# A change to a kernel

A Trainium2 kernel in Tile. Each change is traced through the code before it is run; then its result is given, and at the end why.

## The inputs

From the reference program:

~~~python
kernel_name = 'mk_xattn_ffn_d2_seqx_r4_b32a1e'
~~~

The reference program's inputs, by name, type and shape:

~~~text
x: float32 [32, 128, 256]
ctx_1024: float32 [32, 128, 256]
mask_BxSxS2_ik1: int32 [32, 128, 128]
L0_ffn_w_gate: float32 [768, 256]
L0_ffn_w_up: float32 [768, 256]
L0_ffn_w_down: float32 [256, 768]
L1_xattn_Wq: float32 [256, 1024]
L1_xattn_bq: float32 [1024]
L1_xattn_Wk: float32 [256, 1024]
L1_xattn_bk: float32 [1024]
L1_xattn_Wv: float32 [256, 1024]
L1_xattn_bv: float32 [1024]
L1_xattn_Wo: float32 [1024, 256]
L1_xattn_bo: float32 [256]
L1_xattn_ln_gamma: float32 [256]
L1_xattn_ln_beta: float32 [256]
L1_ffn_W1: float32 [8, 256, 1024]
L1_ffn_b1: float32 [8, 1024]
L1_ffn_W2: float32 [8, 1024, 256]
L1_ffn_b2: float32 [8, 256]
L1_ffn_Wr: float32 [256, 8]
L1_ffn_br: float32 [8]
~~~

## The kernel

This version passes the check below. Parts that the changes do not touch are left out, as marked.

~~~python
from contextlib import ExitStack
import concourse.bass as bass
import concourse.tile as tile
from concourse import bass_isa, mybir
from concourse.masks import make_identity
from concourse._compat import with_exitstack
F32 = mybir.dt.float32
F16 = mybir.dt.float16
I32 = mybir.dt.int32
U32 = mybir.dt.uint32
I16 = mybir.dt.int16
U16 = mybir.dt.uint16
AF = mybir.ActivationFunctionType
ALU = mybir.AluOpType
AX = mybir.AxisListType
PSUM = bass.MemoryType.PSUM
DRAM = bass.MemoryType.DRAM
P = 128
# ... lines 19 to 22 left out
def bc(ap, axis, n):
    u = ap.unsqueeze(axis)
    shape = list(u.shape)
    shape[axis] = n
    return u.to_broadcast(shape)
@with_exitstack
def tile_xattn_ffn_d2(
    ctx: ExitStack,
# ... lines 31 to 47 left out
    w1b,
    w2,
# ... lines 50 to 53 left out
):
    nc = tc.nc
    B, S, D = x.shape
    KD = D // P
    H0 = 16
    HD0 = D // H0
    I0 = w_gate.shape[0]
    M0 = I0 // P
    HD1 = 64
    D1 = H0 * HD1
    M1 = D1 // P
    E = b2.shape[0]
    FF = 1024
    MF = FF // P
# ... lines 68 to 74 stand in the diff
    ct_d = dram.tile([B, P, KD, P], F32, name="ct_d")
    W = 2 * D
    rows_d = dram.tile([B * P, W], F32, name="rows_d")
    TB = 512
    NT = B * P // TB
    HM = M0 // 2
    u_d = dram.tile([NT * 2, P, HM * TB], F32, name="u_d")
    NC = E * B
    toks_d = dram.tile([NC * P, 1], F32, name="toks_d")
    kacc_d = dram.tile([E, D], F32, name="kacc_d")
    NF = 10
    G = 2
    TG = G * P
    v_d = dram.tile([NF * G, P, D1], F32, name="v_d")
    const = ctx.enter_context(tc.tile_pool(name="const", bufs=1, side="left"))
    small = ctx.enter_context(tc.tile_pool(name="small", bufs=4, side="left"))
    ident = const.tile([P, P], F32, name="ident")
    make_identity(nc, ident)
# ... lines 93 to 95 left out
    lt = const.tile([P, E, MF, E], F32, name="lt")
    def ln_stats(tiles, n, tag):
        mv = small.tile([P, n, 2], F32, tag=f"mv{tag}", name=f"mv{tag}")
        for i, t in enumerate(tiles):
# ... lines 100 to 107 left out
    def ln_apply(dst, src, mv, rstd, i):
        nc.vector.tensor_scalar(
            dst, src, mv[:, i, 0:1], rstd[:, i : i + 1], ALU.subtract, ALU.mult
        )
    def global_absmax(parts, name):
        m = const.tile([P, 1], F32, name=f"m_{name}")
        nc.vector.tensor_reduce(m, parts, AX.X, ALU.max)
# ... lines 115 to 117 left out
    def scale_of(g, factor, name):
        s = const.tile([P, 1], F32, name=f"s_{name}")
        nc.vector.tensor_scalar(s, g, factor / QMAX, TINY, ALU.mult, ALU.max)
# ... lines 121 to 123 left out
    wdp = tc.tile_pool(name="wd", bufs=1, side="left")
    wdT = wdp.__enter__().tile([P, M0, D], F32, name="wdT")
    wpool = tc.tile_pool(name="w0", bufs=1, side="right")
# ... lines 127 to 129 left out
    xqp = tc.tile_pool(name="xqp", bufs=1, side="right")
    xqT = xqp.__enter__().tile([P, KD, B * P], F32, name="xqT")
    xn1p = tc.tile_pool(name="xn1p", bufs=1, side="right")
# ... lines 133 to 138 left out
    w2ap = tc.tile_pool(name="w2a", bufs=2, side="left")
# ... lines 140 to 142 left out
    rb1 = w2a.tile([P, E, MF], F32, name="rb1", bufs=1)
    other = w2a.tile([P, E, E], F32, name="other", bufs=1)
    w2es = {}
    def load_w2(e, pool):
        w2es[e] = pool.tile([P, MF, D], F32, tag="w2e", name="w2e")
        nc.sync.dma_start(
            out=w2es[e], in_=w2[e * P : (e + 1) * P, :].rearrange("p (c d) -> p c d", d=D)
        )
    def unrouted(ps, e, c, first, last):
        nc.tensor.matmul(
            ps[:E, :D], lhsT=lt[:, e, c, :], rhs=w2es[e][:, c, :], start=first, stop=last,
        )
    with (
        tc.tile_pool(name="aone", bufs=1, side="left") as one,
        tc.tile_pool(name="aload", bufs=3, side="left") as ld,
        tc.tile_pool(name="awork", bufs=2, side="left") as wk_,
        tc.tile_pool(name="a_sc", bufs=2, space=PSUM) as psc,
        tc.tile_pool(name="a_pt", bufs=2, space=PSUM) as ppt,
        tc.tile_pool(name="a_o", bufs=1, space=PSUM) as po,
        tc.tile_pool(name="a_tr", bufs=1, space=PSUM) as ptr,
    ):
        amax_x = one.tile([P, B], F32, name="amax_x")
        LG = 4
        HQ = 4
        HV = 2 * HD0
        def load(g):
            xg = ld.tile([P, LG, D], F32, tag="xg", name="xg")
            cg = ld.tile([P, LG, D], F32, tag="cg", name="cg")
            mg = ld.tile([P, LG, P], I32, tag="mg", name="mg", bufs=2)
# ... lines 172 to 196 left out
        nc.gpsimd.affine_select(
            out=bmask8, in_=bmask8, pattern=[[-HD0, hpc]], compare_op=ALU.is_ge,
            fill=0.0, base=0, channel_multiplier=1,
        )
        nc.gpsimd.affine_select(
            out=bmask8, in_=bmask8, pattern=[[HD0, hpc]], compare_op=ALU.is_ge,
            fill=0.0, base=HD0 - 1, channel_multiplier=-1,
        )
        bmask = one.tile([P, HQ], F32, name="bmask")
        nc.gpsimd.tensor_tensor(bmask, bmask8[:, :HQ], bmask8[:, HQ:], ALU.add)
        neg16 = one.tile([P, P], F16, name="neg16")
        nc.vector.tensor_scalar_mul(neg16, ident, -10000.0)
        NV = 4
        vaugs = [one.tile([P, H0, HV], F32, name=f"vaug{n}") for n in range(NV)]
        def lpbq(w, dst, name):
# ... lines 212 to 216 left out
            sc = small.tile([P, a * nb], F32, tag="wsc", name=f"wsc_{name}")
# ... lines 218 to 222 left out
            def scales(p):
                nc.vector.tensor_reduce(
                    sc[:, p], flat[:, p], AX.X, ALU.max, apply_absolute_value=True
# ... lines 226 to 236 left out
                ps = ppt.tile([P, 4, P], F32, tag="pt", name="ps_w")
# ... lines 238 to 286 left out
        def turn(b):
            t = tiles[b]
            t["tr"] = ptr.tile([P, 4, P], F32, tag="tr", name="tr")
            for k in range(KD):
                ks = slice(k * P, (k + 1) * P)
                nc.tensor.transpose(t["tr"][:, k, :], t["xn"][:, ks], ident)
                nc.tensor.transpose(t["tr"][:, KD + k, :], of(b, "c")[:, ks], ident)
# ... lines 294 to 330 left out
        def exps(n):
            u = units[n]
            u["pr"] = wk_.tile([P, hpc, P], F32, tag="pr", name="pr")
            for r in range(2):
                for j in range(HQ):
                    nc.scalar.activation(
                        u["pr"][:, r * HQ + j, :], u["scs"][r][:, j, :], AF.Exp,
                        bias=u["nmax"][:, r, j : j + 1],
                    )
        def transposes(n):
            u = units[n]
            u["prT"] = wk_.tile([P, hpc, P], F32, tag="prT", name="prT")
            for r, copy in enumerate((nc.scalar.copy, nc.vector.tensor_copy)):
                pt = ppt.tile([P, HQ, P], F32, tag="pt", name="pt")
                for j in range(HQ):
                    nc.tensor.transpose(pt[:, j, :], u["pr"][:, r * HQ + j, :], ident)
# ... lines 347 to 359 left out
        def out_1(b):
            t = tiles[b]
            t["oT"] = wk_.tile([P, H0 // 4, P], F32, tag="oT", name="oT")
            nc.scalar.copy(t["oT"], t.pop("o"))
        def out_2(b):
            t = tiles[b]
            t["tr"] = ptr.tile([P, H0 // 4, P], F32, tag="tr", name="ot")
            for g in range(H0 // 4):
                nc.tensor.transpose(t["tr"][:, g, :], t["oT"][:, g, :], ident)
# ... lines 369 to 419 left out
        def at(f, i, n=B):
# ... lines 421 to 480 left out
    BT = TB // P
# ... lines 482 to 495 left out
        ps = pmm.tile([P, TB], F32, tag="mm", name="ps_mm")
# ... lines 497 to 504 left out
    with (
        tc.tile_pool(name="bx", bufs=2, side="left") as xl,
        tc.tile_pool(name="b_mm", bufs=4, space=PSUM) as pmm,
        tc.tile_pool(name="b_xt", bufs=2, space=PSUM) as pxt,
        tc.manual_schedule(engines=by_hand),
    ):
# ... lines 511 to 516 left out
        def turn_x(t):
            xq, pts[t] = xqs.pop(t), []
            for k in range(KD):
                pt = pxt.tile([P, BT, P], F32, tag="pt", name="pt_x")
# ... lines 521 to 568 left out
    def take_v(b, h, ps, pool, copy):
        vs = pool.tile([P, 512], F32, tag="vs", name="vs")
        copy(vs, ps)
# ... lines 572 to 574 left out
    with (
        tc.tile_pool(name="bel", bufs=2, side="left") as el,
        tc.tile_pool(name="b_mu", bufs=6, space=PSUM) as pmm,
        tc.tile_pool(name="b_v", bufs=2, space=PSUM) as pv,
        tc.manual_schedule(engines=by_hand),
    ):
# ... lines 581 to 597 left out
        def gate(t, i):
            r = half(gates[t], i)
            nc.vector.scalar_tensor_tensor(
                r, g16s.pop((t, i)), s_g, s16s.pop((t, i)), ALU.mult, ALU.mult
# ... lines 602 to 612 left out
        for t in range(NT):
# ... lines 614 to 618 left out
            if t % 2:
# ... lines 620 to 622 left out
                take_v(b, h, ps_v, el, nc.scalar.copy)
# ... lines 624 to 644 left out
    with (
        tc.tile_pool(name="bq", bufs=2, side="left") as ql,
        tc.tile_pool(name="ub", bufs=5, side="right") as ub,
        tc.tile_pool(name="vp", bufs=5, side="right") as vp,
        tc.tile_pool(name="b_v", bufs=6, space=PSUM) as pv,
        tc.manual_schedule(engines=by_hand),
    ):
# ... lines 652 to 662 left out
        def take(s, h):
            if took:
                copy = nc.vector.tensor_copy if h and s % 2 else nc.scalar.copy
                take_v(1 + s, h, took[h], vp, copy)
        taken = []
        for s, n in enumerate(order):
# ... lines 669 to 684 left out
            nc.vector.scalar_tensor_tensor(r, gs16, s_s, u16, ALU.mult, ALU.mult)
# ... lines 686 to 689 left out
        for b in range(2 + NT * 2, NF * G):
            for h in range(2):
                ps_v = pv.tile([P, 512], F32, tag="v", name="ps_vf")
                project_v(b, h, ps_v)
                take_v(b, h, ps_v, vp, nc.scalar.copy)
# ... lines 695 to 697 left out
    nc.vector.tensor_tensor(
        g_o, global_absmax(flat(amax["o"]), "o"), s_u, ALU.mult
    )
    s_o, i_o = scale_of(g_o, 1.0, "o")
    k_o = const.tile([P, 1], F32, name="k_o")
    nc.vector.tensor_tensor(k_o, i_o, s_u, ALU.mult)
    cstack = ExitStack()
    def cpool(name, bufs, **at):
        return cstack.enter_context(tc.tile_pool(name=name, bufs=bufs, **at))
    cw = cpool("cw", 1, side="right")
# ... lines 708 to 714 stand in the diff
    wo_s = cw.tile([P, M1, D], F32, name="wo_s")
    c_weights = [(wv_s, wv), (wk_s, wk), (wq_s, wq)]
    wr_s = cw.tile([P, KD, E], F32, name="wr_s")
    nc.scalar.dma_start(out=wr_s, in_=wr.rearrange("(k p) e -> p k e", p=P))
    bqk = cw.tile([P, 2, M1], F32, name="bqk")
    with nc.allow_non_contiguous_dma(reason="biases by partition, 4 KB each"):
        nc.scalar.dma_start(out=bqk[:, 0, :], in_=bq.rearrange("(m p) -> p m", p=P))
        nc.scalar.dma_start(out=bqk[:, 1, :], in_=bk.rearrange("(m p) -> p m", p=P))
    rows = {}
    bvT = cw.tile([P, M1], F32, name="bvT")
    with nc.allow_non_contiguous_dma(reason="a bias by partition, 4 KB"):
# ... lines 726 to 728 left out
    for n, v in (("bo", bo), ("gamma", gamma), ("beta", beta), ("br", br)):
        rows[n] = cw.tile([P, v.shape[0]], F32, name=f"row_{n}")
        nc.scalar.dma_start(out=rows[n], in_=v.partition_broadcast(P))
    acc = we_.tile([P, D], F32, tag="acc", name="acc", bufs=1)
    def value_bias(m0, m1):
        for m in range(m0, m1):
            if m == 0:
                nc.vector.tensor_scalar_mul(acc, wo_s[:, m, :], bvT[:, m : m + 1])
            else:
                nc.vector.scalar_tensor_tensor(
                    acc, wo_s[:, m, :], bvT[:, m : m + 1], acc, ALU.mult, ALU.add
                )
    def value_bias_joins():
# ... lines 742 to 754 stand in the diff
    def load_c(g):
        b0 = g * G
        x2 = ld.tile([P, G, D], F32, tag="x2", name="x2c")
        nc.sync.dma_start(out=x2, in_=x2_d[b0 : b0 + G].rearrange("b s d -> s b d"))
        cT = ld.tile([P, KD, TG], F32, tag="cT", name="cT", bufs=4)
        for i in range(G):
            nc.sync.dma_start(out=cT[:, :, i * P : (i + 1) * P], in_=ct_d[b0 + i])
        groups_[g] = dict(x2=x2, cT=cT)
    def stats(tiles_, n, tag):
        mv = small.tile([P, n, 2], F32, tag=f"mv{tag}", name=f"mv{tag}")
        for i, t in enumerate(tiles_):
# ... lines 766 to 776 left out
    def norm_apply(g):
# ... lines 778 to 782 left out
        nc.gpsimd.tensor_tensor(rb, r, bc(rows["bo"], 1, G), ALU.add)
        xb = rs.tile([P, G, D], F32, tag="xb", name="x2b")
        nc.gpsimd.tensor_tensor(xb, s["x2"], bc(rows["beta"], 1, G), ALU.add)
        s.update(r=r, rb=rb, xb=xb)
    def turn_group(g):
        s = groups_[g]
        pt = pmm.tile([P, KD, TG], F32, tag="mm", name="pt_c")
        for k in range(KD):
            for i in range(G):
                nc.tensor.transpose(
                    pt[:, k, i * P : (i + 1) * P],
                    s["r"][:, i, k * P : (k + 1) * P], ident,
                )
        s["pt_r"] = pt
    def turned_group(g):
        s = groups_[g]
        s["rT"] = we_.tile([P, KD, TG], F32, tag="rT", name="rT")
        nc.vector.tensor_copy(s["rT"], s.pop("pt_r"))
    def step(g, n):
        s = groups_[g]
        if "kT" not in s:
            if g >= NF:
                s["v"] = qkv.tile([P, G, D1], F32, tag="v", name="v")
            s["kT"] = qkv.tile([P, M1, TG], F32, tag="kT", name="kT")
            s["qT"] = qkv.tile([P, M1, TG], F32, tag="qT", name="qT")
        if n < M1:
            m = n
            ps = pmm.tile([P, 2, TG], F32, tag="mm", name="ps_qk")
            for j, (w_, src) in enumerate(((wk_s, s["cT"]), (wq_s, s["rT"]))):
# ... lines 812 to 816 left out
            def take():
                nc.scalar.activation(
                    s["kT"][:, m, :], ps[:, 0, :], AF.Identity, bias=bqk[:, 1, m : m + 1]
                )
                nc.vector.tensor_scalar(
                    s["qT"][:, m, :], ps[:, 1, :], bqk[:, 0, m : m + 1], HD1**-0.5,
                    ALU.add, ALU.mult,
                )
        else:
            i, n2 = divmod(n - M1, 2)
            cols = slice(n2 * 512, (n2 + 1) * 512)
            ps = pmm.tile([P, 512], F32, tag="mm", name="ps_v")
# ... lines 829 to 845 left out
    def scores_c(n):
# ... lines 847 to 849 left out
        scs = [psc.tile([P, 4, P], F32, tag=f"sc{p}", name=f"sc_c{p}") for p in range(2)]
        for mm in range(4):
            m = hf * 4 + mm
            for par in range(2):
                half = slice(par * HD1, (par + 1) * HD1)
                nc.tensor.matmul(
                    scs[par][:, mm, :], lhsT=s["qT"][half, m, tok],
# ... lines 857 to 859 left out
    def maxima(n):
        u = units[n]
        for par in range(2):
            nmax = small.tile([P, 4], F32, tag="nmaxc", name="nmaxc")
            nc.vector.tensor_reduce(nmax, u["scs"][par], AX.X, ALU.max, negate=True)
            u["nmax"].append(nmax)
        u["pr"] = wk_.tile([P, 8, P], F32, tag="pr", name="pr_c")
        u["sums"] = small.tile([P, 8], F32, tag="sumsc", name="sumsc")
    def exps(n, par):
        u = units[n]
        for mm in range(4):
            h = 2 * mm + par
            nc.scalar.activation(
                u["pr"][:, h, :], u["scs"][par][:, mm, :], AF.Exp,
                bias=u["nmax"][par][:, mm : mm + 1], accum_out=u["sums"][:, h : h + 1],
            )
    def normal_c(n):
# ... lines 877 to 879 left out
        pr = u["pr"]
        for j, eng in ((0, nc.vector), (4, nc.gpsimd)):
            eng.tensor_tensor(
                pr[:, j : j + 4, :], pr[:, j : j + 4, :], bc(rsum[:, j : j + 4], 2, P),
                ALU.mult,
            )
    def transpose_c(n):
        u = units[n]
        pts = []
        for j in range(0, 8, 4):
            pt = ppt.tile([P, 4, P], F32, tag="pt", name="pt_p")
            for h in range(4):
                nc.tensor.transpose(pt[:, h, :], u["pr"][:, j + h, :], ident)
            pts.append(pt)
        u["prT"] = wk_.tile([P, 8, P], F32, tag="prT", name="prT_c")
        for j in range(2):
            nc.scalar.copy(u["prT"][:, 4 * j : 4 * j + 4, :], pts[j])
    def values_c(n):
        b, hf = divmod(n, 2)
        s, i, u = groups_[b // G], b % G, units.pop(n)
        o_ps = po.tile([P, 4, P], F32, tag="o", name="o_c")
        for mm in range(4):
            for par in range(2):
                c0 = (hf * 8 + 2 * mm + par) * HD1
                nc.tensor.matmul(
                    o_ps[par * HD1 : (par + 1) * HD1, mm, :],
# ... lines 906 to 909 left out
            tiles[b] = dict(oT=wk_.tile([P, M1, P], F32, tag="oT", name="oT"))
        nc.scalar.copy(tiles[b]["oT"][:, hf * 4 : hf * 4 + 4, :], o_ps)
    def project_o(b):
        t = tiles[b]
        t["y_ps"] = po.tile([P, 512], F32, tag="o", name="y_ps")
# ... lines 915 to 924 left out
    def finish_2(b):
        t, s, i = tiles[b], groups_[b // G], b % G
        mv, rstd = t["ln"]
        y = t["y"]
        row = wk_.tile([P, W], F32, tag="row", name="row")
        nc.vector.scalar_tensor_tensor(
            y, y, mv[:, 0, 0:1], rows["gamma"], ALU.subtract, ALU.mult
        )
        nc.vector.scalar_tensor_tensor(
            row[:, :D], y, rstd, s["xb"][:, i, :], ALU.mult, ALU.add
        )
        t["row"] = row
    def finish_3(b):
        t = tiles[b]
        t["ln"] = stats([t["row"][:, :D]], 1, "e")
    def finish_4(b):
        t = tiles[b]
        row = t["row"]
        ln_apply(row[:, D:], row[:, :D], *t["ln"], 0)
        nc.sync.dma_start(out=rows_d[b * P : (b + 1) * P, :], in_=row)
    def turn(b):
        t = tiles[b]
        pt = ppt.tile([P, 4, P], F32, tag="pt", name="pt_n")
        for k in range(KD):
            nc.tensor.transpose(pt[:, k, :], t["row"][:, D + k * P : D + (k + 1) * P], ident)
        t["l_ps"] = pt[:, KD, :E]
        t["spare"] = pt[:, KD + 1, : 2 * E]
        t["xnT"] = wk_.tile([P, KD, P], F32, tag="xnT", name="xnT", bufs=1)
        nc.scalar.copy(t["xnT"], pt[:, :KD, :])
    def logits(b):
        t = tiles[b]
        for k in range(KD):
            nc.tensor.matmul(
                t["l_ps"], lhsT=t["xnT"][:, k, :], rhs=wr_s[:, k, :],
                start=(k == 0), stop=(k == KD - 1),
            )
    def route(b):
        t = tiles[b]
        lg = small.tile([P, E], F32, tag="lg", name="lg")
        nc.vector.tensor_tensor(lg, t.pop("l_ps"), rows["br"], ALU.add)
        top = small.tile([P, 8], F32, tag="top", name="top")
        nc.vector.max(top, lg)
        idx = small.tile([P, 8], U32, tag="idx", name="idx")
        nc.vector.max_index(idx, top, lg)
        idf = small.tile([P, 1], F32, tag="idf", name="idf")
        nc.vector.tensor_copy(idf, idx[:, 0:1])
        t["onehot"] = small.tile([P, E], F16, tag="onehot", name="onehot")
        nc.vector.tensor_scalar(t["onehot"], iota[:, :E], idf, None, ALU.is_equal)
    def count(b, spare):
        t = tiles[b]
        t["c_ps"] = spare
        for i, w_ in enumerate((below, ones)):
# ... lines 977 to 980 left out
    def place(b):
        t = tiles.pop(b)
        c_ps, onehot = t["c_ps"], t["onehot"]
        at = small.tile([P, E], F32, tag="at", name="at")
        nc.vector.tensor_tensor(at, c_ps[:, :E], free, ALU.add)
        nc.vector.tensor_tensor(free, c_ps[:, E : 2 * E], free, ALU.add)
        nc.vector.tensor_tensor(at, at, onehot, ALU.mult)
        slot = small.tile([P, 1], F32, tag="slot", name="slot")
        nc.vector.tensor_reduce(slot, at, AX.X, ALU.add)
        slot_i = small.tile([P, 1], I32, tag="slot_i", name="slot_i")
        nc.vector.tensor_copy(slot_i, slot)
        if b >= B - NL:
            e = b - (B - NL)
            nc.vector.tensor_single_scalar(
                end_c[:, e : e + 1], slot_i, 7, ALU.arith_shift_right
            )
            nc.vector.tensor_single_scalar(
                end_p[:, e : e + 1], slot_i, P - 1, ALU.bitwise_and
            )
            nc.vector.tensor_scalar(
                end_v[:, e : e + 1], slot, -1.0, tid_far[:, b : b + 1], ALU.mult, ALU.add
            )
            return
        nc.gpsimd.indirect_dma_start(
            out=toks_d, out_offset=bass.IndirectOffsetOnAxis(ap=slot_i, axis=0),
            in_=tid[:, b : b + 1], in_offset=None,
        )
    units = {}
    with (
        tc.tile_pool(name="bdn", bufs=2, side="right") as dn,
        tc.tile_pool(name="b_dn", bufs=3, space=PSUM) as pdn,
        tc.manual_schedule(engines=by_hand),
    ):
# ... lines 1014 to 1032 left out
        for n in range(ND):
            oq, x1 = oqs.pop(n), x1s.pop(n)
# ... lines 1035 to 1043 left out
            nc.vector.tensor_tensor(x1, ps, x1, ALU.add)
# ... lines 1045 to 1047 left out
            if n % 2 == 0 and c_weights:
                t_, w_ = c_weights.pop(0)
# ... lines 1050 to 1055 left out
            if n in (ND - 8, ND - 7, ND - 6):
                value_bias(*{ND - 8: (0, 3), ND - 7: (3, 6), ND - 6: (6, M1)}[n])
# ... lines 1058 to 1068 left out
    res = ctx.enter_context(tc.tile_pool(name="res", bufs=1, side="left"))
    tid_i = res.tile([P, B], I32, name="tid_i")
    nc.gpsimd.iota(tid_i, pattern=[[P, B]], base=0, channel_multiplier=1)
    tid = res.tile([P, B], F32, name="tid")
    nc.vector.tensor_copy(tid, tid_i)
    tid_far = res.tile([P, B], F32, name="tid_far")
    nc.vector.tensor_scalar_add(tid_far, tid, -2.0 * B * P)
    ones = res.tile([P, P], F16, name="ones")
    nc.gpsimd.memset(ones, 1.0)
    below = res.tile([P, P], F16, name="below")
    nc.gpsimd.affine_select(
        out=below, in_=ones, pattern=[[1, P]], compare_op=ALU.is_gt,
        fill=0.0, base=0, channel_multiplier=-1,
    )
    first_i = res.tile([P, E], I32, name="first_i")
    nc.gpsimd.iota(first_i, pattern=[[B * P, E]], base=0, channel_multiplier=0)
    first_r = res.tile([P, E], F32, name="first_r")
    nc.vector.tensor_copy(first_r, first_i)
    free = res.tile([P, E], F32, name="free")
    nc.vector.tensor_copy(free, first_r)
    NL = 2
    toks = res.tile([P, NC // P, P], F32, name="toks")
    end_c = res.tile([P, NL], I32, name="end_c")
    end_p = res.tile([P, NL], I32, name="end_p")
    end_v = res.tile([P, NL], I32, name="end_v")
    NP, NX = 1, 4
    W1N = w1b.shape[1]
    w1s = [res.tile([P, W1N], F32, name=f"w1s{i}") for i in range(NP)]
    w2s = [res.tile([P, MF * D], F32, name=f"w2s{i}") for i in range(NP)]
    kbs = [res.tile([P, D], F32, name=f"kb{i}") for i in range(NP)]
    xbs = [res.tile([P, W], F32, name=f"xb{i}") for i in range(NX)]
    iota_i = res.tile([P, P], I32, name="iota_i")
    nc.gpsimd.iota(iota_i, pattern=[[1, P]], base=0, channel_multiplier=0)
    iota = res.tile([P, P], F32, name="iota")
    nc.vector.tensor_copy(iota, iota_i)
    for i in range(NX):
        nc.gpsimd.memset(xbs[i], 0.0)
    far_i = res.tile([P, NC], I32, name="far_i")
    nc.gpsimd.iota(far_i, pattern=[[1, NC]], base=2 * B * P, channel_multiplier=NC)
# ... lines 1108 to 1119 stand in the diff
        if n >= 0:
            if not ps_ks:
                ps_ks.append(pmm.tile([P, 512], F32, tag="mm", name="ps_k2"))
            for _ in range(many):
                e, c = rest.pop(0)
                unrouted(ps_ks[0], e, c, (e, c) == (NU, 0), not rest)
                if c == MF - 1 and e + 2 < E:
                    load_w2(e + 2, cw2)
        return nothing
# ... lines 1129 to 1135 stand in the diff
        placing = []
        values_of(0)
        for n in range(M1):
            step(0, n)()
            if n == M1 // 2:
                scores_c(0)
                maxima(0)
            if n == M1 // 2 + 1:
                exps(0, 0)
# ... lines 1145 to 1149 left out
        for n in range(N):
# ... lines 1151 to 1158 left out
            else:
                fill = [
                    (lambda k=3 * u + j: step(g + 1, k)) if g + 1 < NG
                    else (lambda n=3 * u + j: others(n))
# ... lines 1163 to 1166 left out
            if not short:
# ... lines 1168 to 1173 left out
                if done is not None:
                    finish_4(done)
# ... lines 1176 to 1185 left out
                if hf and b > 0:
                    finish_2(b - 1)
                take()
                if done is not None:
                    turn(done)
# ... lines 1191 to 1194 left out
                if hf and b > 0:
                    finish_3(b - 1)
                take()
                if done is not None:
                    logits(done)
# ... lines 1200 to 1203 left out
                if done is not None:
                    route(done)
                    if done > 0:
                        place(done - 1)
            else:
                scores_c(n + 1)
                maxima(n + 1)
                if hf and placing:
                    place(placing.pop())
                if hf and b > 0:
                    finish_1(b - 1)
                if done is not None:
                    finish_4(done)
# ... lines 1217 to 1226 left out
                if hf:
                    take = fill[1]()
                    take()
                    if b > 0:
                        finish_2(b - 1)
                else:
                    if b > 0:
                        project_o(b - 1)
                    if done is not None:
                        turn(done)
                values_c(n)
                normal_c(n + 1)
                if hf:
                    fill[2]()()
                    if b > 0:
                        finish_3(b - 1)
# ... lines 1243 to 1245 left out
                if done is not None:
                    logits(done)
                    if done > 0:
                        count(done - 1, tiles[done]["spare"])
                        placing.append(done - 1)
                    route(done)
            if u == 0 and not short and g + 2 < NG:
                norm_stats(g + 2)
            if u == 2 and not short and g + 2 < NG:
                norm_apply(g + 2)
                if g + 3 < NG:
# ... lines 1257 to 1479 stand in the diff
    "L1_xattn_Wq", "L1_xattn_bq", "L1_xattn_Wk", "L1_xattn_bk",
    "L1_xattn_Wv", "L1_xattn_bv", "L1_xattn_Wo", "L1_xattn_bo",
    "L1_xattn_ln_gamma", "L1_xattn_ln_beta",
    "W1b1", "W2", "L1_ffn_b2", "L1_ffn_Wr", "L1_ffn_br",
]
def _arrays(inputs):
    import numpy as np
    a = {k: np.ascontiguousarray(v) for k, v in inputs.items()}
    w1, b1, w2 = a.pop("L1_ffn_W1"), a.pop("L1_ffn_b1"), a.pop("L1_ffn_W2")
    e, d, h = w1.shape
    a["W1b1"] = np.concatenate(
# ... lines 1491 to 1494 left out
        axis=1,
    )
    a["W2"] = np.ascontiguousarray(
        w2.reshape(e, h // P, P, d).transpose(0, 2, 1, 3).reshape(e * P, h // P * d)
# ... lines 1499 to 1520 left out
~~~

## The check

Each version is built for the chip and then run in the instruction-level simulator with its race detector on. The run must end, and the outputs must be finite and agree with the reference within bounds. A version can fail by a data race, a semaphore race, a deadlock, NaN or inf, wrong values, a read of memory that it has not written, or a refusal by the build. The simulator fills memory that was never written with NaN and refuses most reads of bytes that still belong to an earlier tile. Tile gives a tile its slot at its first write; tiles of one tag take their slots in the order in which the code first writes them, while other ready work may be reordered; a deadlock over slots is found when the kernel is built.

## Change 1, to the kernel above

~~~diff
--- before.py
+++ after.py
@@ -68,7 +68,11 @@
     NB = (B * S - E) // P + E
     NW = 3
     NB = -(-NB // NW) * NW
-    SEQ = [(s % NW) * (NB // NW) + s // NW for s in range(NB)]
+    EB, NT1 = 3, 3
+    NB -= EB
+    NM = NB - NT1
+    TE = -(-(E * (EB * P - 1) + 1) // P)
+    SEQ = [(s % NW) * (NM // NW) + s // NW for s in range(NM)] + [*range(NM, NB)]
     dram = ctx.enter_context(tc.tile_pool(name="dram", bufs=1, space=DRAM))
     x1_d = dram.tile([B, P, D], F32, name="x1_d")
     x2_d = dram.tile([B, P, D], F32, name="x2_d")
@@ -708,7 +712,7 @@
     ld = cpool("cld", 2, side="right")
     rs = cpool("cres", 4, side="right")
     we_ = cpool("cearly", 2, side="right")
-    pmm = cpool("c_mm", 2, space=PSUM)
+    pmm = ctx.enter_context(tc.tile_pool(name="c_mm", bufs=2, space=PSUM))
     wq_s = cw.tile([P, KD, D1], F32, name="wq_s")
     wk_s = cw.tile([P, KD, D1], F32, name="wk_s")
     wv_s = cw.tile([P, KD, D1], F32, name="wv_s")
@@ -742,13 +746,38 @@
         ps = pmm.tile([P, 512], F32, tag="mm", name="ps_b")
         nc.tensor.matmul(ps[:, :D], lhsT=ones32, rhs=acc, start=True, stop=True)
         nc.vector.tensor_tensor(rows["bo"], ps[:, :D], rows["bo"], ALU.add)
-    def first_weights():
-        nc.sync.dma_start(out=w1s[0], in_=w1b[0:P, :])
-        nc.sync.dma_start(out=w2s[0], in_=w2[0:P, :])
-    def first_rest():
+    def early_pick():
+        have = res.tile([P, E], F32, name="have")
+        nc.vector.tensor_tensor(have, free, first_r, ALU.subtract)
+        top = res.tile([P, 8], F32, name="top_e")
+        nc.vector.max(top, have)
+        idx = res.tile([P, 8], U32, name="idx_e")
+        nc.vector.max_index(idx, top, have)
+        idf = res.tile([P, 1], F32, name="idf_e")
+        nc.vector.tensor_copy(idf, idx[:, 0:1])
+        nc.vector.tensor_copy(early_i, idf)
+        nc.vector.tensor_scalar(
+            first_e, iota[:, :E], idf, float(EB * P), ALU.is_equal, ALU.mult
+        )
+        nc.vector.tensor_tensor(first_e, first_e, first_r, ALU.add)
+        e = nc.sync.value_load(early_i[0:1, 0:1], min_val=0, max_val=E - 1)
+        with nc.allow_non_contiguous_dma(reason="places by partition, 1.5 KB"):
+            nc.sync.dma_start(
+                out=tok_f,
+                in_=toks_d[bass.ds(e * (B * P), EB * P), :].rearrange(
+                    "(c p) o -> p (c o)", p=P
+                ),
+            )
+        nc.sync.dma_start(out=w1s[0], in_=w1b[bass.ds(e * P, P), :])
+        nc.sync.dma_start(out=w2s[0], in_=w2[bass.ds(e * P, P), :])
+        early["e"] = e
+    def early_rest():
         nc.sync.dma_start(
-            out=kbs[0], in_=kacc_d[0:1, :].rearrange("e d -> (e d)").partition_broadcast(P)
-        )
+            out=kbs[0],
+            in_=kacc_d[bass.ds(early["e"], 1), :]
+            .rearrange("e d -> (e d)").partition_broadcast(P),
+        )
+    early = {}
     NG = B // G
     N = B * 2
     groups_, tiles = {}, {}
@@ -1108,12 +1137,20 @@
     far = res.tile([P, NC], F32, name="far")
     nc.vector.tensor_copy(far, far_i)
     nc.sync.dma_start(out=toks_d.rearrange("(p c) o -> p (c o)", p=P), in_=far)
+    early_i = res.tile([P, 1], I32, name="early_i")
+    first_e = res.tile([P, E], F32, name="first_e")
+    tok_f = res.tile([P, EB], F32, name="tok_f")
+    tok_e = res.tile([P, EB], I32, name="tok_e")
+    tok_i = res.tile([P, NB], I32, name="tok_i")
+    used_i = res.tile([P, 1], I32, name="used_i")
+    plan = res.tile([P, 2, NB], I32, name="plan")
+    dw = ctx.enter_context(tc.tile_pool(name="dwork", bufs=2, side="left"))
     qkv = cpool("cqkv", 2, side="left")
     wk_ = cpool("cwork", 2, side="left")
     cw2 = cpool("cw2", 2, side="left")
-    psc = cpool("c_sc", 1, space=PSUM)
-    ppt = cpool("c_pt", 2, space=PSUM)
-    po = cpool("c_o", 2, space=PSUM)
+    psc = ctx.enter_context(tc.tile_pool(name="c_sc", bufs=1, space=PSUM))
+    ppt = ctx.enter_context(tc.tile_pool(name="c_pt", bufs=2, space=PSUM))
+    po = ctx.enter_context(tc.tile_pool(name="c_o", bufs=2, space=PSUM))
     rest = [(e, c) for e in range(NU, E) for c in range(MF)]
     ps_ks = []
     def others(n, many=2):
@@ -1129,7 +1166,144 @@
     def others_done():
         nc.vector.tensor_tensor(kacc, ps_ks[0][:E, :D], kacc, ALU.add)
         nc.sync.dma_start(out=kacc_d, in_=kacc)
-        first_rest()
+        early_rest()
+    out_rows = out.rearrange("b s d -> (b s) d")
+    def place_of(t):
+        if t < EB:
+            return tok_e[:, t : t + 1]
+        return tok_i[:, SEQ[t - EB] : SEQ[t - EB] + 1]
+    def buf(t):
+        s = t - EB
+        return 0 if s < 0 or s >= NM else (s + 1) % NW
+    def fetch(t):
+        nc.gpsimd.indirect_dma_start(
+            out=xbs[t % NX], out_offset=None, in_=rows_d,
+            in_offset=bass.IndirectOffsetOnAxis(ap=place_of(t), axis=0),
+            bounds_check=B * P - 1, oob_is_err=False,
+        )
+    def turn_d(t):
+        xb = xbs[t % NX]
+        tr = ppt.tile([P, 4, P], F32, tag="pt", name="tr_d")
+        for k in range(KD):
+            nc.tensor.transpose(tr[:, k, :], xb[:, D + k * P : D + (k + 1) * P], ident)
+        xbT = dw.tile([P, KD, P], F32, tag="xbT", name="xbT")
+        (nc.scalar.copy if t <= EB else nc.vector.tensor_copy)(xbT, tr[:, :KD, :])
+        return xbT
+    def inner(t, xbT):
+        wb = w1s[buf(t)]
+        hT = dw.tile([P, MF, P], F32, tag="hT", name="hT")
+        for q in range(2):
+            h_ps = psc.tile([P, 4, P], F32, tag=f"sc{q}", name="h_ps")
+            for c4 in range(4):
+                c = q * 4 + c4
+                for k in range(KD):
+                    nc.tensor.matmul(
+                        h_ps[:, c4, :],
+                        lhsT=wb[:, k * FF + c * P : k * FF + (c + 1) * P],
+                        rhs=xbT[:, k, :], start=(k == 0), stop=(k == KD - 1),
+                    )
+            for c4 in range(4):
+                c = q * 4 + c4
+                b1c = wb[:, KD * FF + c : KD * FF + c + 1]
+                if c4 < 2 or t < EB:
+                    nc.scalar.activation(hT[:, c, :], h_ps[:, c4, :], AF.Relu, bias=b1c)
+                else:
+                    nc.vector.tensor_scalar(
+                        hT[:, c, :], h_ps[:, c4, :], b1c, 0.0, ALU.add, ALU.max
+                    )
+        return hT
+    xks = {}
+    def keep(t):
+        xks[t] = dw.tile([P, D], F32, tag="xk", name="xk", bufs=3)
+        (nc.gpsimd if t < EB else nc.vector).tensor_tensor(
+            xks[t], xbs[t % NX][:, :D], kbs[buf(t)], ALU.add
+        )
+    def outer(t, hT):
+        if t not in xks:
+            keep(t)
+        w2t = w2s[buf(t)].rearrange("p (c d) -> p c d", d=D)
+        y_ps = (pmm if t < EB else po).tile(
+            [P, 512], F32, tag="mm" if t < EB else "o", name="y_d"
+        )
+        for c in range(MF):
+            nc.tensor.matmul(
+                y_ps[:, :D], lhsT=hT[:, c, :], rhs=w2t[:, c, :],
+                start=(c == 0), stop=(c == MF - 1),
+            )
+        yb = dw.tile([P, D], F32, tag="yb", name="yb")
+        nc.vector.tensor_tensor(yb, y_ps[:, :D], xks.pop(t), ALU.add)
+        nc.gpsimd.indirect_dma_start(
+            out=out_rows, out_offset=bass.IndirectOffsetOnAxis(ap=place_of(t), axis=0),
+            in_=yb, in_offset=None, bounds_check=B * P - 1, oob_is_err=False,
+        )
+    pl = {}
+    def plan_blocks():
+        col0 = res.tile([P, E], F32, name="col0")
+        nc.vector.tensor_scalar_mul(col0, first_e, 1.0 / P)
+        cnt = res.tile([P, E], F32, name="cnt")
+        nc.vector.tensor_tensor(cnt, free, first_e, ALU.subtract)
+        nblk = res.tile([P, E], I32, name="nblk")
+        nc.vector.tensor_scalar(nblk, cnt, 63.5, 1.0 / P, ALU.add, ALU.mult)
+        nblk_f = res.tile([P, E], F32, name="nblk_f")
+        nc.vector.tensor_scalar_max(nblk_f, nblk, 1.0)
+        endb = res.tile([P, E], F32, name="endb")
+        nc.vector.tensor_tensor_scan(endb, nblk_f, pl["zero"], 0.0, ALU.add, ALU.add)
+        base = res.tile([P, E], F32, name="base")
+        nc.vector.tensor_tensor(base, endb, nblk_f, ALU.subtract)
+        work = wk_.tile([P, 8, P], F32, tag="prT", name="planw").rearrange("p a b -> p (a b)")
+        view = iter_views(work)
+        ge = view(NB, E)
+        nc.vector.tensor_tensor(ge, bc(iota[:, :NB], 2, E), bc(endb, 1, NB), ALU.is_ge)
+        eb = res.tile([P, NB], F32, name="eb")
+        nc.vector.tensor_reduce(eb, ge, AX.X, ALU.add)
+        nc.vector.tensor_scalar_min(eb, eb, float(E - 1))
+        new = res.tile([P, NB], F32, name="new")
+        nc.vector.tensor_tensor(new[:, 1:], eb[:, 1:], eb[:, : NB - 1], ALU.not_equal)
+        for s in range(NW):
+            nc.vector.memset(new[:, SEQ[s] : SEQ[s] + 1], 1.0)
+        for i, v in enumerate((eb, new)):
+            nc.vector.tensor_copy(plan[:, i, :], v)
+        shift = res.tile([P, E], F32, name="shift")
+        nc.vector.tensor_tensor(shift, col0, base, ALU.subtract)
+        own = view(NB, E)
+        nc.vector.tensor_tensor(own, bc(iota[:, :E], 1, NB), bc(eb, 2, E), ALU.is_equal)
+        nc.vector.tensor_tensor(own, own, bc(shift, 1, NB), ALU.mult)
+        col = res.tile([P, NB], F32, name="col")
+        nc.vector.tensor_reduce(col, own, AX.X, ALU.add)
+        nc.vector.tensor_tensor(col, col, iota[:, :NB], ALU.add)
+        pick = view(NC // P, NB)
+        for k in range(NC // P):
+            nc.vector.tensor_scalar(
+                pick[:, k, :], col, float(-k * P), pl["pid"], ALU.add, ALU.is_equal
+            )
+        at, add = view(NL, P), view(NL, NB)
+        for e in range(NL):
+            nc.vector.tensor_scalar(at[:, e, :], iota, end_p[:, e : e + 1], None, ALU.is_equal)
+            nc.vector.tensor_scalar(
+                add[:, e, :], col, end_c[:, e : e + 1], end_v[:, e : e + 1],
+                ALU.is_equal, ALU.mult,
+            )
+        nc.vector.tensor_copy(used_i, endb[:, E - 1 : E])
+        pl.update(pick=pick, at=at, add=add)
+    def iter_views(work):
+        pos = [0]
+        def view(a, b):
+            pos[0] += a * b
+            return work[:, pos[0] - a * b : pos[0]].rearrange("p (a b) -> p a b", a=a)
+        return view
+    def list_blocks():
+        tok_ps = ppt.tile([P, 4, P], F32, tag="pt", name="tok_ps")
+        for k in range(NC // P):
+            nc.tensor.matmul(
+                tok_ps[:, 0, :NB], lhsT=toks[:, k, :], rhs=pl["pick"][:, k, :],
+                start=(k == 0), stop=False,
+            )
+        for e in range(NL):
+            nc.tensor.matmul(
+                tok_ps[:, 0, :NB], lhsT=pl["at"][:, e, :], rhs=pl["add"][:, e, :],
+                start=False, stop=(e == NL - 1),
+            )
+        nc.vector.tensor_copy(tok_i, tok_ps[:, 0, :NB])
     with tc.manual_schedule(engines=by_hand):
         norm_stats(1)
         norm_apply(1)
@@ -1257,223 +1431,113 @@
                     load_c(g + 3)
             if u == 3 and not short and g + 2 < NG:
                 turn_group(g + 2)
-            if n == 8:
-                first_weights()
+            if n == 2 * (TE + 2) + 1:
+                early_pick()
+            if n == 2 * (TE + 2) + 3:
+                nc.vector.tensor_copy(tok_e, tok_f)
+            if 0 <= n - 2 * (TE + 2) - 4 < EB:
+                fetch(n - 2 * (TE + 2) - 4)
             if n == N - 8:
                 load_w2(NU, cw2)
                 load_w2(NU + 1, cw2)
+        pid_i = res.tile([P, 1], I32, name="pid_i")
+        nc.gpsimd.iota(pid_i, pattern=[[0, 1]], base=0, channel_multiplier=1)
+        pl["zero"] = res.tile([P, E], F32, name="zero")
+        nc.gpsimd.memset(pl["zero"], 0.0)
         project_o(B - 1)
         finish_4(B - 2)
+        pl["pid"] = res.tile([P, 1], F32, name="pid")
+        nc.vector.tensor_copy(pl["pid"], pid_i)
         turn(B - 2)
         finish_1(B - 1)
+        others(0, 6)
+        finish_2(B - 1)
+        finish_3(B - 1)
         logits(B - 2)
         count(B - 3, tiles[B - 2]["spare"])
-        others(0, 6)
+        xbT = turn_d(0)
+        finish_4(B - 1)
         route(B - 2)
-        finish_2(B - 1)
-        finish_3(B - 1)
         place(B - 3)
         nc.sync.dma_start(
             out=toks, in_=toks_d.rearrange("(k c p) o -> c k (p o)", p=P, c=P)
         )
-        finish_4(B - 1)
         turn(B - 1)
+        others(0, 4)
+        logits(B - 1)
         count(B - 2, tiles[B - 1]["spare"])
-        logits(B - 1)
-        others(0, 4)
+        route(B - 1)
         place(B - 2)
-        route(B - 1)
+        others(0, len(rest))
+        others_done()
         c_ps = po.tile([P, 512], F32, tag="o", name="c_ps")
         count(B - 1, c_ps[:, : 2 * E])
-        others(0, len(rest))
         place(B - 1)
-        others_done()
+        hT = inner(0, xbT)
+        plan_blocks()
+        for t in range(EB):
+            keep(t)
+        xbT = turn_d(1)
+        outer(0, hT)
+        list_blocks()
+        for t in range(EB, EB + NX - 1):
+            fetch(t)
+        hT = inner(1, xbT)
+        xbT = turn_d(2)
+        outer(1, hT)
+        hT = inner(2, xbT)
+        xbT = turn_d(EB)
+        outer(2, hT)
     cstack.close()
-    FAR = float(1 << 20)
-    with (
-        tc.tile_pool(name="dr", bufs=1, side="left") as dr,
-        tc.tile_pool(name="dwork", bufs=3, side="left") as wk_,
-        tc.tile_pool(name="d_tr", bufs=2, space=PSUM) as ptr,
-        tc.tile_pool(name="d_h", bufs=2, space=PSUM) as ph,
-        tc.tile_pool(name="d_y", bufs=2, space=PSUM) as py,
-    ):
+    with tc.tile_pool(name="dr", bufs=1, side="left") as dr:
         for i in range(NP, NW):
             w1s.append(dr.tile([P, W1N], F32, name=f"w1s{i}"))
             w2s.append(dr.tile([P, MF * D], F32, name=f"w2s{i}"))
             kbs.append(dr.tile([P, D], F32, name=f"kb{i}"))
-        pid_i = dr.tile([P, 1], I32, name="pid_i")
-        nc.gpsimd.iota(pid_i, pattern=[[0, 1]], base=0, channel_multiplier=1)
-        pid = dr.tile([P, 1], F32, name="pid")
-        nc.vector.tensor_copy(pid, pid_i)
-        zero = dr.tile([P, E], F32, name="zero")
-        nc.gpsimd.memset(zero, 0.0)
-        col0 = dr.tile([P, E], F32, name="col0")
-        nc.vector.tensor_scalar_mul(col0, first_r, 1.0 / P)
-        cnt = dr.tile([P, E], F32, name="cnt")
-        nc.vector.tensor_tensor(cnt, free, first_r, ALU.subtract)
-        nblk = dr.tile([P, E], I32, name="nblk")
-        nc.vector.tensor_scalar(nblk, cnt, 63.5, 1.0 / P, ALU.add, ALU.mult)
-        nblk_f = dr.tile([P, E], F32, name="nblk_f")
-        nc.vector.tensor_scalar_max(nblk_f, nblk, 1.0)
-        endb = dr.tile([P, E], F32, name="endb")
-        nc.vector.tensor_tensor_scan(endb, nblk_f, zero, 0.0, ALU.add, ALU.add)
-        base = dr.tile([P, E], F32, name="base")
-        nc.vector.tensor_tensor(base, endb, nblk_f, ALU.subtract)
-        ge = dr.tile([P, NB, E], F32, name="ge")
-        nc.vector.tensor_tensor(ge, bc(iota[:, :NB], 2, E), bc(endb, 1, NB), ALU.is_ge)
-        eb = dr.tile([P, NB], F32, name="eb")
-        nc.vector.tensor_reduce(eb, ge, AX.X, ALU.add)
-        nc.vector.tensor_scalar_min(eb, eb, float(E - 1))
-        new = dr.tile([P, NB], F32, name="new")
-        nc.vector.tensor_tensor(new[:, 1:], eb[:, 1:], eb[:, : NB - 1], ALU.not_equal)
-        for s in range(NW):
-            nc.vector.memset(new[:, SEQ[s] : SEQ[s] + 1], 1.0 if s else 0.0)
-        plan1 = dr.tile([P, 2], I32, name="plan1")
-        plan = dr.tile([P, 2, NB], I32, name="plan")
-        for i, v in enumerate((eb, new)):
-            nc.vector.tensor_copy(plan1[:, i : i + 1], v[:, SEQ[1] : SEQ[1] + 1])
-        def plan_others():
-            for i, v in enumerate((eb, new)):
-                nc.vector.tensor_copy(plan[:, i, :], v)
-        shift = dr.tile([P, E], F32, name="shift")
-        nc.vector.tensor_tensor(shift, col0, base, ALU.subtract)
-        own = dr.tile([P, NB, E], F32, name="own")
-        nc.vector.tensor_tensor(
-            own, bc(iota[:, :E], 1, NB), bc(eb, 2, E), ALU.is_equal
-        )
-        nc.vector.tensor_tensor(own, own, bc(shift, 1, NB), ALU.mult)
-        col = dr.tile([P, NB], F32, name="col")
-        nc.vector.tensor_reduce(col, own, AX.X, ALU.add)
-        nc.vector.tensor_tensor(col, col, iota[:, :NB], ALU.add)
-        pick = dr.tile([P, NC // P, NB], F32, name="pick")
-        for k in range(NC // P):
-            nc.vector.tensor_scalar(
-                pick[:, k, :], col, float(-k * P), pid, ALU.add, ALU.is_equal
-            )
-        at = dr.tile([P, NL, P], F32, name="at")
-        add = dr.tile([P, NL, NB], F32, name="add")
-        for e in range(NL):
-            nc.vector.tensor_scalar(at[:, e, :], iota, end_p[:, e : e + 1], None, ALU.is_equal)
-            nc.vector.tensor_scalar(
-                add[:, e, :], col, end_c[:, e : e + 1], end_v[:, e : e + 1],
-                ALU.is_equal, ALU.mult,
-            )
-        tok_ps = ptr.tile([P, 2, P], F32, tag="tr", name="tok_ps")
-        for k in range(NC // P):
-            nc.tensor.matmul(
-                tok_ps[:, 0, :NB], lhsT=toks[:, k, :], rhs=pick[:, k, :],
-                start=(k == 0), stop=False,
-            )
-        for e in range(NL):
-            nc.tensor.matmul(
-                tok_ps[:, 0, :NB], lhsT=at[:, e, :], rhs=add[:, e, :],
-                start=False, stop=(e == NL - 1),
-            )
-        tok_i = dr.tile([P, NB], I32, name="tok_i")
-        nc.vector.tensor_copy(tok_i, tok_ps[:, 0, :NB])
-        def gather(dst, table, idx, bound):
-            nc.gpsimd.indirect_dma_start(
-                out=dst, out_offset=None, in_=table,
-                in_offset=bass.IndirectOffsetOnAxis(ap=idx, axis=0),
-                bounds_check=bound, oob_is_err=False,
-            )
-        out_rows = out.rearrange("b s d -> (b s) d")
-        def fetch(s):
-            j = SEQ[s]
-            gather(xbs[s % NX], rows_d, tok_i[:, j : j + 1], B * P - 1)
         exps_, news = {}, {}
         def fetch_1(s):
             j = SEQ[s]
-            row = (
-                [plan1[0:1, i : i + 1] for i in range(2)] if s == 1
-                else [plan[0:1, i, j : j + 1] for i in range(2)]
-            )
-            exps_[s] = nc.sync.value_load(row[0], min_val=0, max_val=E - 1)
-            news[s] = nc.sync.value_load(row[1], min_val=0, max_val=1)
+            exps_[s] = nc.sync.value_load(plan[0:1, 0, j : j + 1], min_val=0, max_val=E - 1)
+            news[s] = nc.sync.value_load(plan[0:1, 1, j : j + 1], min_val=0, max_val=1)
             nc.sync.dma_start(
-                out=w1s[s % NW], in_=w1b[bass.ds(exps_[s] * P, P), :], cond=news[s] > 0
+                out=w1s[buf(EB + s)], in_=w1b[bass.ds(exps_[s] * P, P), :], cond=news[s] > 0
             )
         def fetch_2(s):
             e, new_ = exps_.pop(s), news.pop(s)
             nc.sync.dma_start(
-                out=w2s[s % NW], in_=w2[bass.ds(e * P, P), :], cond=new_ > 0
+                out=w2s[buf(EB + s)], in_=w2[bass.ds(e * P, P), :], cond=new_ > 0
             )
             nc.sync.dma_start(
-                out=kbs[s % NW],
+                out=kbs[buf(EB + s)],
                 in_=kacc_d[bass.ds(e, 1), :].rearrange("e d -> (e d)").partition_broadcast(P),
                 cond=new_ > 0,
             )
-        def turn(j):
-            xb = xbs[j % NX]
-            tr = ptr.tile([P, KD, P], F32, tag="tr", name="tr_d")
-            for k in range(KD):
-                nc.tensor.transpose(tr[:, k, :], xb[:, D + k * P : D + (k + 1) * P], ident)
-            xbT = wk_.tile([P, KD, P], F32, tag="xbT", name="xbT")
-            nc.vector.tensor_copy(xbT, tr)
-            return xbT
-        def inner(j, xbT):
-            wb = w1s[j % NW]
-            hT = wk_.tile([P, MF, P], F32, tag="hT", name="hT")
-            for q in range(2):
-                h_ps = ph.tile([P, 4, P], F32, tag="h", name="h_ps")
-                for c4 in range(4):
-                    c = q * 4 + c4
-                    for k in range(KD):
-                        nc.tensor.matmul(
-                            h_ps[:, c4, :],
-                            lhsT=wb[:, k * FF + c * P : k * FF + (c + 1) * P],
-                            rhs=xbT[:, k, :], start=(k == 0), stop=(k == KD - 1),
-                        )
-                for c4 in range(4):
-                    c = q * 4 + c4
-                    b1c = wb[:, KD * FF + c : KD * FF + c + 1]
-                    if c4 < 2:
-                        nc.scalar.activation(
-                            hT[:, c, :], h_ps[:, c4, :], AF.Relu, bias=b1c
-                        )
-                    else:
-                        nc.vector.tensor_scalar(
-                            hT[:, c, :], h_ps[:, c4, :], b1c, 0.0, ALU.add, ALU.max
-                        )
-            return hT
-        def outer(j, hT):
-            xk = wk_.tile([P, D], F32, tag="xk", name="xk")
-            nc.vector.tensor_tensor(xk, xbs[j % NX][:, :D], kbs[j % NW], ALU.add)
-            w2t = w2s[j % NW].rearrange("p (c d) -> p c d", d=D)
-            y_ps = py.tile([P, 512], F32, tag="y", name="y_d")
-            for c in range(MF):
-                nc.tensor.matmul(
-                    y_ps[:, :D], lhsT=hT[:, c, :], rhs=w2t[:, c, :],
-                    start=(c == 0), stop=(c == MF - 1),
-                )
-            yb = wk_.tile([P, D], F32, tag="yb", name="yb")
-            nc.vector.tensor_tensor(yb, y_ps[:, :D], xk, ALU.add)
-            nc.gpsimd.indirect_dma_start(
-                out=out_rows, out_offset=bass.IndirectOffsetOnAxis(
-                    ap=tok_i[:, SEQ[j] : SEQ[j] + 1], axis=0
-                ),
-                in_=yb, in_offset=None, bounds_check=B * P - 1, oob_is_err=False,
-            )
         with tc.manual_schedule(engines={mybir.EngineType.PE, mybir.EngineType.DVE}):
-            for s in range(NX - 1):
-                fetch(s)
-            fetch_1(1)
-            fetch_2(1)
-            nxt = turn(0)
-            plan_others()
-            fetch_1(2)
-            fetch_2(2)
-            for s in range(NB):
-                hT = inner(s, nxt)
-                if s + NW < NB:
+            used = nc.values_load(used_i[0:1, 0:1], min_val=1, max_val=NB)
+            for s in range(NW):
+                fetch_1(s)
+                fetch_2(s)
+            nxt = xbT
+            for s in range(NM):
+                hT = inner(EB + s, nxt)
+                if s + NW < NM:
                     fetch_1(s + NW)
+                if s + 1 < NM:
+                    nxt = turn_d(EB + s + 1)
+                if s + NX - 1 < NM:
+                    fetch(EB + s + NX - 1)
+                outer(EB + s, hT)
+                if s + NW < NM:
+                    fetch_2(s + NW)
+        def last(s):
+            with tc.If(used > s):
+                fetch(EB + s)
+                fetch_1(s)
+                fetch_2(s)
+                outer(EB + s, inner(EB + s, turn_d(EB + s)))
                 if s + 1 < NB:
-                    nxt = turn(s + 1)
-                if s + NX - 1 < NB:
-                    fetch(s + NX - 1)
-                outer(s, hT)
-                if s + NW < NB:
-                    fetch_2(s + NW)
+                    last(s + 1)
+        last(NM)
 _INS = [
     "x", "ctx_1024", "mask_BxSxS2_ik1",
     "L0_ffn_w_gate", "L0_ffn_w_up", "L0_ffn_w_down",
~~~

### Trace

1. The hunks in order.
   - Constants: `EB`, `NT1`, `NM`, `TE` and a new `SEQ`.
   - `pmm` moves from `cstack` to `ctx`.
   - `first_weights`/`first_rest` become `early_pick`/`early_rest`, touching `have`, `first_e`, `early_i`, `tok_f`, `w1s[0]`, `w2s[0]`, `kbs[0]`.
   - New `res` tiles and a pool `dw` (bufs 2, left) opened before `qkv`. `psc`, `ppt`, `po` move to `ctx`.
   - New helpers `fetch`, `turn_d`, `inner`, `keep`, `outer`, `plan_blocks`, `list_blocks`.
   - Loop hooks for the early work, a reordered tail and three early blocks.
   - Final phase: 33 fixed blocks, then nested `tc.If` blocks.

2. Sizes. `hpc` is 8 because `bmask8` splits into two halves of `HQ` = 4, so HD0 = 16, D = 256, KD = 2. With D1 = 1024, M1 = 8; MF = 8, W = 512, TG = 256. `nc.vector.max` into 8 places and the hook positions fit E = 8, B = 32, S = 128. The printed input shapes with `B, S, D = x.shape` and `E = b2.shape[0]` give E and B directly; most of the large tiles below depend on neither.

3. Block counts. NB = 4088//128 + 8 = 39, then 36; NM = 33; TE = ceil((8*383+1)/128) = 24. After 24 tiles there are 3072 tokens, so the fullest expert has at least 384 and its first three blocks are full. The remaining 3712 tokens need at most 28 + 8 = 36 blocks, including an expert left with none and counted as one. That closes on `NB -= EB`.

4. Is tile 23 placed when `early_pick` runs at n = 53? At n = 52, b = 26; the tail's order gives `done` = 24, and `place(done - 1)` places tile 23. The definition of `done` is left out; the printed order agrees with b-2. The hook follows in program order, so `free` holds 24 tiles. The rows of tiles 0 to 23 precede `fetch` at n = 56, 57, 58.

5. Plan arithmetic. `nblk` for a count of 1 is 64.5/128 = 0.504, rounding to 1; 128 gives 1.496, rounding to 1; 0 gives 0, raised to 1. For an early expert 7, `col0` is 227 and j - base is at most 35 - 7 = 28, so `col` is at most 255, inside NC = 256. An unused block therefore reads far places, which `bounds_check` drops. The last tiles' `end_v` turns 2BP + slot into the token number. No wrong row found.

6. Weight buffers. `buf(EB+s)` is (s+1)%3 for s < 33. The first three get 1, 2, 0, each with `new` set to 1 at `SEQ` 0, 11, 22. At s = 3, `SEQ` is 1 and buffer 1 held block 0. At s = 32, `SEQ` is 32 in buffer 0; s = 33 uses buffer 0 and compares with block 32. The conditional load keeps the proper weights.

7. Row buffers. `fetch(3)`, `fetch(4)`, `fetch(5)` write xbs 3, 0, 1. Could `fetch(5)` overtake readers of block 1? `keep(0..2)` and `turn_d(1)` are written before it. xbs[2] is next written by `fetch(6)`, after `turn_d(2)`. Every read is of bytes that a fetch or the memset wrote.

8. Slots and banks. PSUM pools hold 2+2+2+2 = 8 banks, exactly the eight of the Trainium skill's PSUM page. `b_dn` takes 3 earlier, beside `c_mm`'s 2, and closes. `turn_d(0)` can use the `pt` slot beside `turn(B-2)`; `place(B-3)` precedes `turn(B-1)`. `xk` has three slots for three `keep` calls, consumed by `outer(0..2)`. xbT and hT never need a third. `ps_ks` holds one `mm` slot until `others_done`, and `outer(0)` comes later. No slot cycle found.

9. Same-bank groups. `logits(B-1)` finishes before `count(B-2, ...)` starts in the same bank. The PSUM page says a first matmul clears bits, not data, so finished logits survive. `planw` needs 288+288+72+256+72 = 976 of 1024 words; each view is written before its matmul or reduction.

10. SBUF space. `dw` now lives at the same time as every pool of the attention phase. Does it fit? Left side, bytes per partition, printed tiles:
   - `res` before the change: w1s 8224, w2s 8192, kbs 1024, xbs 8192, toks 1024, iotas 1024, far tiles 2048, small ones about 1088: 30816.
   - `qkv`: v, kT, qT at 8192, twice: 49152.
   - `wk_`: pr, prT, oT at 4096 and row at 2048, twice, plus xnT 1024: 29696.
   - `cw2`: 16384. `ident` and `lt`: 2560.
   - New `dw`: xbT 2048, hT 8192, xk 3072, yb 2048: 15360.
   - New `res` tiles: about 1600.

   Left total: 145568.

11. Right side: `cw` has wq, wk, wv, wo at 8192, rows 3072 and small ones about 192: 36032. `ld`: x2 4096 and cT 8192: 12288. `rs`: xb 8192, and rb 8192 if it sits there. `we_`: acc 1024, rT 4096. Together 69824. The allocation line of `r` is left out; omitting it, as well as y, `small` and hidden constants, the two sides make 215392.

12. The Trainium skill's SBUF page puts the usable part at about 208 KiB of the 224 active, after the descriptor scratch: 212992 bytes. The partial total exceeds it by 2400. rb's pool is also hidden; a two-slot pool would take 4096 off, but r, one slot or more of 2048, gives at least 2048 back. The omitted y, `small` (four slots per tag), `kacc` and `ones32` add several KiB more. Before the change the same sum is 215392 - 16960 = 198432, leaving room for these.

13. Does the change free anything in this phase? No. The removed `dr`, `dwork` and PSUM tiles belonged to the later phase, and `cstack.close()` follows the early blocks. `planw` reuses a `prT` slot, which only avoids further growth. `dw` is opened beside `qkv`, `wk_` and `cw2`, so its 15 KiB cannot reuse their bytes. The doubt left is that the 208 KiB figure is approximate: a build that offered nearly all 224 KiB would hold this total.

14. Weighing. Plan, early pick, buffer rotation, slots and banks close. The riskiest ordering, `fetch(4)` over xbs[0], is closed by the earlier `keep` calls. What remains is the space: the attention phase with `dw` open goes past the usable SBUF of the skill's page. Such a fault would be met at the build, before any run. The forecast is a refusal for lack of space, with real uncertainty about the exact limit.

Verdict before the run: the build refuses it (chance of passing: 42 in 100).

### Result

The version was refused by the build.

~~~text
ValueError: Not enough space for pool "cw2" with 16 kb per partition, max_allocated=0 in MemoryType.SB. There was 1.3125 kb per partition left
  Pool allocated at kernel.py:710
  line 1582, in kernel: tile_xattn_ffn_d2(tc, *args)
~~~

## Trying a fix

Steps 10 to 13 found this. The message names `cw2`, which needs 16 KB with 1.3125 KB left: 14.6875 KB short. `dw`, opened beneath it, holds 15 KB. A repair can take that pool out of the attention phase, reusing slots already idle in the tail.

~~~diff
--- before.py
+++ after.py
@@ -1145,7 +1145,6 @@
     used_i = res.tile([P, 1], I32, name="used_i")
     plan = res.tile([P, 2, NB], I32, name="plan")
-    dw = ctx.enter_context(tc.tile_pool(name="dwork", bufs=2, side="left"))
+    wk_ = ctx.enter_context(tc.tile_pool(name="cwork", bufs=2, side="left"))
     qkv = cpool("cqkv", 2, side="left")
-    wk_ = cpool("cwork", 2, side="left")
     cw2 = cpool("cw2", 2, side="left")
     psc = ctx.enter_context(tc.tile_pool(name="c_sc", bufs=1, space=PSUM))
@@ -1187,10 +1186,10 @@
         for k in range(KD):
             nc.tensor.transpose(tr[:, k, :], xb[:, D + k * P : D + (k + 1) * P], ident)
-        xbT = dw.tile([P, KD, P], F32, tag="xbT", name="xbT")
+        xbT = wk_.tile([P, KD, P], F32, tag="oT", name="xbT")
         (nc.scalar.copy if t <= EB else nc.vector.tensor_copy)(xbT, tr[:, :KD, :])
         return xbT
     def inner(t, xbT):
         wb = w1s[buf(t)]
-        hT = dw.tile([P, MF, P], F32, tag="hT", name="hT")
+        hT = wk_.tile([P, MF, P], F32, tag="pr", name="hT")
         for q in range(2):
             h_ps = psc.tile([P, 4, P], F32, tag=f"sc{q}", name="h_ps")
@@ -1215,5 +1214,7 @@
     xks = {}
     def keep(t):
-        xks[t] = dw.tile([P, D], F32, tag="xk", name="xk", bufs=3)
+        xks[t] = (qkv if t < EB else wk_).tile(
+            [P, D], F32, tag=("kT", "qT", "v")[t] if t < EB else "prT", name="xk"
+        )
         (nc.gpsimd if t < EB else nc.vector).tensor_tensor(
             xks[t], xbs[t % NX][:, :D], kbs[buf(t)], ALU.add
@@ -1231,5 +1232,5 @@
                 start=(c == 0), stop=(c == MF - 1),
             )
-        yb = dw.tile([P, D], F32, tag="yb", name="yb")
+        yb = wk_.tile([P, D], F32, tag="row", name="yb")
         nc.vector.tensor_tensor(yb, y_ps[:, :D], xks.pop(t), ALU.add)
         nc.gpsimd.indirect_dma_start(
~~~

Removing `dw` returns 15 KB against 14.6875 KB missing, so `cw2` should fit with 320 bytes over. `wk_` now outlives `cstack`, as the handed-over `xbT` needs. `pr`, `prT`, `oT` and `row` are idle before their new uses, and three `xk` tiles take separate `qkv` tags, so no slot cycle is expected. The thin margin, hidden lines of the last loop rounds and a fault never yet reached in a run remain as risks. Chance of passing: 70 in 100.

The patched version passed the check.

The pass confirms that the attention phase now fits and that the borrowed slots close no cycle. That `wk_` and `qkv` slots are idle there rested partly on left-out lines. The patch cures the fault for the check. It gives up separate slots for block work, takes `xk` from three slots to two in the late blocks, and keeps `wk_` open to the end, with 320 bytes to spare by its count. The patched version was not run on a chip.

## Why change 1 failed

The rule is that pools open at the same moment must fit the partition together; it comes from the build's message. Before the change the work pool of the last phase was opened only after `cstack.close()`, so it took bytes that the attention pools had given back. Opened on `ctx` before they close, it could reuse none of those bytes.

On a chip. The build refuses this version, so no program exists and nothing reaches a chip.

The trace in hindsight. The forecast was right. Steps 10 to 12 decided it, and their sums recount. The excess of 2400 bytes in step 12 was a floor: the message shows 15040, so some 12 KiB sat in tiles not counted, if the limit is 212992. The refusal settles the outcome that step 13 left in doubt, though it does not print the limit. The pass of the patched version bears out that space was the fault that stopped the build. Step 2 rests on inferred E and B, step 4 on the left-out definition of `done`, and step 11 on the unseen pools of `r` and `rb`.

To carry over. When a change opens a later phase's work pool alongside an earlier phase's pools to overlap them, add slots times bytes for every pool open at that moment, and count nothing freed by pools that only lived later.
